# A change to a kernel

A Trainium2 kernel in raw Bass. Each change is traced through the code before it is run; then its result is given, and at the end why.

## The inputs

From the reference program:

~~~python
kernel_name = 'mk_gnn_ffn_d1_gnn_r8_cb85c2'
~~~

The reference program's inputs, by name, type and shape:

~~~text
x: float32 [384, 1024]
src: int32 [6144]
dst: int32 [6144]
edge_type_5: int32 [6144]
L0_gnn_edge_type_weights: float32 [4]
L0_gnn_wq: float32 [1024, 1024]
L0_gnn_bq: float32 [1024]
L0_gnn_wk: float32 [1024, 1024]
L0_gnn_bk: float32 [1024]
L0_gnn_wv: float32 [1024, 1024]
L0_gnn_bv: float32 [1024]
L0_gnn_wiq: float32 [1024, 1024]
L0_gnn_biq: float32 [1024]
L0_gnn_wik: float32 [1024, 1024]
L0_gnn_bik: float32 [1024]
L0_gnn_wiv: float32 [1024, 1024]
L0_gnn_biv: float32 [1024]
L0_gnn_wo: float32 [1024, 1024]
L0_gnn_bo: float32 [1024]
L0_ffn_q_w: float32 [1024, 1024]
L0_ffn_k_w: float32 [1024, 1024]
L0_ffn_v_w: float32 [64, 1024, 128]
L0_ffn_o_w: float32 [64, 128, 1024]
L0_ffn_sel_v_w: float32 [64, 1024]
L0_ffn_sel_o_w: float32 [64, 1024]
L0_ffn_route_scale: float32 [1]
~~~

## The kernel

This version passes the check below. Parts that the changes do not touch are left out, as marked.

~~~python
import concourse.bass as bass
from concourse import mybir
from contextlib import ExitStack
P = 128
N = 384
NT = N // P
D = 1024
KT = D // P
HALF = D // 2
EDGES = 6144
CHUNKS = EDGES // P
GD = 64
PAIRS = D // P
FH = 8
FE = 8
GROUPS = 2 * FH
# ... lines 17 to 19 left out
NO_EDGE = -(2.0 ** 120)
RING = 3
U_PAIR = 3 * PAIRS
U_WO = U_PAIR + 3 * PAIRS
U_ROUTER = U_WO + 8
U_HEAD = U_ROUTER + 1
HEAD_UNITS = 10
BODY_UNITS = 18
U_LOOP = U_HEAD + HEAD_UNITS
# ... lines 29 to 34 stand in the diff
        self.sem, self.n, self.turns = sem, 0, 0
    def add(self, instruction):
        instruction.then_inc(self.sem, 1)
        self.n += 1
    def value(self):
        return self.turns + self.n
    def enter(self, turn, per_turn):
        self.start, self.per_turn = self.n, per_turn
        self.turns = turn * per_turn
# ... lines 44 to 46 left out
def gnn_switch_kernel(nc, x_in, units, biases, bo, edge_type_weights, route_scale, edge_cols, src_row, dst_row, out):
    fp32, f32r, bf16 = mybir.dt.float32, mybir.dt.float32r, mybir.dt.bfloat16
    fp16, int32 = mybir.dt.float16, mybir.dt.int32
    ALU, ACT, AX = mybir.AluOpType, mybir.ActivationFunctionType, mybir.AxisListType.X
    ctx = ExitStack()
    with ctx:
        def sb(name, shape, dt):
            return ctx.enter_context(nc.sbuf_tensor(name, shape, dt))
        def sem(name):
            return ctx.enter_context(nc.semaphore(name))
        w_raw = sb("w_raw", [P, RING, D], fp32)
        w_hi = sb("w_hi", [P, RING, D], f32r)
        w_lo = sb("w_lo", [P, RING, D], f32r)
        hT_hi, hT_lo = sb("hT_hi", [P, KT, N], f32r), sb("hT_lo", [P, KT, N], f32r)
# ... lines 61 to 63 left out
        oT_hi, oT_lo = hT_hi, hT_lo
        gc_hi, gc_lo = qT_hi, qT_lo
        q2_hi, q2_lo = sb("q2_hi", [P, N], f32r), sb("q2_lo", [P, N], f32r)
        k2_hi, k2_lo = sb("k2_hi", [P, N], f32r), sb("k2_lo", [P, N], f32r)
        v2_hi, v2_lo = sb("v2_hi", [P, NT, 2 * P], f32r), sb("v2_lo", [P, NT, 2 * P], f32r)
        pT_hi, pT_lo = sb("pT_hi", [P, NT, N], f32r), sb("pT_lo", [P, NT, N], f32r)
        x = sb("x", [P, NT, D], fp32)
        mask8 = sb("mask8", [P, NT, N], fp32)
        v2T = sb("v2T", [P, N], fp32)
        gates = sb("gates", [P, NT, GROUPS * FE], fp32)
        scratch = sb("scratch", [P, 6144], fp32)
        normed = scratch[:, 3072:6144].rearrange("p (t d) -> p t d", t=NT)
# ... lines 76 to 78 left out
        counts = scratch[:, 0:NT * N].rearrange("p (t n) -> p t n", t=NT)
        types = scratch[:, 1152:2304].bitcast(int32)
        picked = scratch[:, 2304:3456]
        S = scratch[:, 0:6 * N].rearrange("p (t n) -> p t n", t=6)
        route = scratch[:, 0:3072].rearrange("p (a g e) -> p a g e", a=8, e=FE)
        gate_rows = scratch[:, 0:3072].rearrange("p (e n) -> p e n", e=FE)
        F = scratch[:, 3072:3072 + NT * N].rearrange("p (t n) -> p t n", t=NT)
        gated = scratch[:, 4224:4224 + 2 * N].rearrange("p (b n) -> p b n", b=2)
        context = scratch[:, 4992:4992 + N]
        v_sum = scratch[:, 5376:5376 + N].rearrange("p (t d) -> p t d", t=NT)
        gateT = scratch[0:FH * FE, 5760:5760 + N]
# ... lines 90 to 97 left out
        bias = sb("bias", [P, 6, KT], fp32)
# ... lines 99 to 106 left out
        w8 = sb("w8", [P, 4], fp32)
# ... lines 108 to 113 left out
        mx = sb("mx", [P, 6], fp32)
        neg_mx = sb("neg_mx", [P, 6], fp32)
        row_sum = sb("row_sum", [P, 6], fp32)
        inv_sum = sb("inv_sum", [P, 6], fp32)
        holds = sb("holds", [P, 6], fp32)
        best = sb("best", [P, 6, 3 * GROUPS], fp32)
        v_gate = sb("v_gate", [P, NT, FE], fp32)
        bank = [ctx.enter_context(nc.psum_tensor(f"bank{i}", [P, 512], fp32)) for i in range(8)]
# ... lines 122 to 128 stand in the diff
        qkv_hi_done, qkv_lo_done = sem("qkv_hi_done"), sem("qkv_lo_done")
        rows_landed, keys_made = sem("rows_landed"), sem("keys_made")
        hot_ready, hot_used, counts_done = sem("hot_ready"), sem("hot_used"), sem("counts_done")
        etw_abs_ready, etw_exp, etw_exp1, etw_log = (sem("etw_abs_ready"), sem("etw_exp"), sem("etw_exp1"),
                                                     sem("etw_log"))
        v2_cleared, mask_ready, dve_step = sem("v2_cleared"), sem("mask_ready"), sem("dve_step")
        q2_hi_done, q2_lo_done, k2_hi_done, k2_lo_done = (sem("q2_hi_done"), sem("q2_lo_done"), sem("k2_hi_done"),
                                                          sem("k2_lo_done"))
        v2T_ready, v2_back, v2_hi_done, v2_lo_done = (sem("v2T_ready"), sem("v2_back"), sem("v2_hi_done"),
                                                      sem("v2_lo_done"))
        scores_done, max_ready, exp_done, norm_done = (sem("scores_done"), sem("max_ready"), sem("exp_done"),
                                                       sem("norm_done"))
        probs_T, pT_hi_done, pT_lo_done = sem("probs_T"), sem("pT_hi_done"), sem("pT_lo_done")
        pair_out_first, pair_out = sem("pair_out_first"), sem("pair_out")
        oT_hi_done, oT_lo_done, bo_added = sem("oT_hi_done"), sem("oT_lo_done"), sem("bo_added")
        router_exp, gates_ready, gates_T, gateT_ready = (sem("router_exp"), sem("gates_ready"), sem("gates_T"),
                                                         sem("gateT_ready"))
        gates_stored, rows_ready = sem("gates_stored"), sem("rows_ready")
        fq_hi_done, fq_lo_done, fk_hi_done, fk_lo_done = (sem("fq_hi_done"), sem("fq_lo_done"), sem("fk_hi_done"),
                                                          sem("fk_lo_done"))
        v_gated, fv_hi_done, fv_lo_done = sem("v_gated"), sem("fv_hi_done"), sem("fv_lo_done")
        f_scores, f_max, f_exp, f_norm = sem("f_scores"), sem("f_max"), sem("f_exp"), sem("f_norm")
        f_probs_T, f_pT_hi, f_pT_lo = sem("f_probs_T"), sem("f_pT_hi"), sem("f_pT_lo")
        f_context, context_ready = sem("f_context"), sem("context_ready")
        gated_ready, gc_hi_done, gc_lo_done, out_added = (sem("gated_ready"), sem("gc_hi_done"), sem("gc_lo_done"),
                                                          sem("out_added"))
        out_stored = sem("out_stored")
        bo_row = scratch[:, 0:D]
        x_tiles = x_in.rearrange("(t p) d -> p t d", p=P)
        out_tiles = out.rearrange("(t p) d -> p t d", p=P)
        block = ctx.enter_context(nc.Block())
# ... lines 160 to 166 stand in the diff
                for s in range(RING):
                    sp.wait_ge(lo_ready, turn * RING + (s - RING + 1))
                    sp.dma_start(w_raw[:, s, :], units[turn * RING + s]).then_inc(raw_landed[s], 16)
            for f in range(2):
                for t in range(NT):
                    sp.wait_ge(out_added, 6 * FH + NT * f + t + 1)
                    sp.dma_start(out_tiles[:, t, f * HALF:(f + 1) * HALF],
                                 x[:, t, f * HALF:(f + 1) * HALF]).then_inc(out_stored, 16)
            sp.wait_ge(out_stored, 16 * 2 * NT)
        @block.gpsimd
        def _(pool):
# ... lines 178 to 192 left out
            pool.iota(iota_i[:], pattern=[[1, N]], base=0, channel_multiplier=0).then_inc(pool_consts, 1)
            pool.iota(chunk_base[:], pattern=[[4, CHUNKS]], base=32, channel_multiplier=0).then_inc(pool_consts, 1)
# ... lines 195 to 201 left out
            pool.affine_select(out=eye_self[:], in_=eye_self[:], compare_op=ALU.not_equal, fill=2.0 ** (30 - 127),
                               base=0, pattern=[[-1, P]], channel_multiplier=1).then_inc(pool_consts, 1)
# ... lines 204 to 215 left out
        def _(act):
            n_consts = 0
            for dst, src in ((bias[:], biases), (edge[:], edge_cols),
                             (etw[:], edge_type_weights.partition_broadcast(P)),
                             (rs[:], route_scale.partition_broadcast(P))):
                act.dma_start(dst, src).then_inc(consts_landed, 16)
                n_consts += 1
            act.dma_start(bo_row, bo.partition_broadcast(P)).then_inc(bo_landed, 16)
            def hi_at(base, step, per):
                first, turn = base
                u = first + step
                s = u % RING
                landed = 16 * (u // RING + 1)
                act.wait_ge(raw_landed[s], turn * (16 * per // RING) + landed)
                act.wait_ge(unit_used, turn * per + (u - (RING - 1)))
                act.activation(w_hi[:, s, :], w_raw[:, s, :], ACT.Copy).then_inc(hi_ready, 1)
            def hi_fixed(u, fresh=False):
                s = u % RING
                act.wait_ge(raw_landed[s], 16 * (u // RING + 1))
                if not fresh:
                    act.wait_ge(unit_used, u - (RING - 1))
                act.activation(w_hi[:, s, :], w_raw[:, s, :], ACT.Copy).then_inc(hi_ready, 1)
# ... lines 238 to 244 stand in the diff
            act.activation(etw_abs[:], w8[:], ACT.Ln).then_inc(etw_log, 1)
            hi_fixed(0, fresh=True)
            hi_fixed(1, fresh=True)
            hi_fixed(2, fresh=True)
            hT_his(0)
            def load_rows(piece_words):
                act.dma_start(rows[:, 0, :], src_row[piece_words].partition_broadcast(P)).then_inc(rows_landed, 16)
                act.dma_start(rows[:, 1, :], dst_row[piece_words].partition_broadcast(P)).then_inc(rows_landed, 16)
            act.wait_ge(bo_added, 1)
            load_rows(0)
            with act.Fori(0, PAIRS) as j:
                for i, dst in enumerate((qT_hi, kT_hi, vT_hi)):
                    act.wait_ge(unit_used, j * 3 + i + 1)
                    act.activation(dst[:, j, :], bank[i][:, 0:N], ACT.Identity,
                                   bias=bias[:, i, bass.ds(j, 1)]).then_inc(qkv_hi_done, 1)
# ... lines 260 to 262 left out
            def q2_hi_of(turn, b):
                act.wait_ge(unit_used, U_PAIR + 1 + turn * 3)
                act.activation(q2_hi[:], bank[6][:, 0:N], ACT.Identity, bias=b).then_inc(q2_hi_done, 1)
            def k2_hi_of(turn, b):
                act.wait_ge(unit_used, U_PAIR + 2 + turn * 3)
                act.activation(k2_hi[:], bank[6][:, 0:N], ACT.Identity, bias=b).then_inc(k2_hi_done, 1)
            def v2_hi_of(pair):
                act.wait_ge(v2_back, pair + 1)
                act.activation(v2_hi.rearrange("p t (a d) -> p t a d", a=2)[:, :, :, 0:GD],
                               bank[7][:, 0:N].rearrange("p (t a d) -> p t a d", t=NT, a=2),
                               ACT.Copy).then_inc(v2_hi_done, 1)
            def pT_hi_of(pair, head):
                for m in range(NT):
# ... lines 276 to 278 left out
                    act.activation(pT_hi[:, m, :], bank[NT * head + m][:, 0:N], ACT.Copy).then_inc(pT_hi_done, 1)
# ... lines 280 to 285 left out
            def oT_hi_of(pair, at):
                act.wait_ge(pair_out, pair + 1)
                act.activation(oT_hi[:, at, :], bank[7][:, 0:N], ACT.Copy).then_inc(oT_hi_done, 1)
# ... lines 289 to 291 left out
            hi_fixed(U_PAIR + 4)
            exp_of(0, 0)
            exp_of(0, 1)
            with act.Fori(1, PAIRS) as j:
                hi_at((U_PAIR, j), 2, 3)
                q2_hi_of(j, bias[:, 3, bass.ds(j, 1)])
                v2_hi_of(j - 1)
                pT_hi_of(j - 1, 0)
                hi_at((U_PAIR, j), 3, 3)
# ... lines 301 to 308 stand in the diff
            pT_hi_of(PAIRS - 1, 0)
            pT_hi_of(PAIRS - 1, 1)
            oT_hi_of(PAIRS - 1, PAIRS - 1)
            for u in range(U_WO + 3, U_ROUTER + 3):
                hi_fixed(u)
            hT_his(KT)
            act.wait_ge(unit_used, U_ROUTER + 1)
            act.activation(route[:, 0].rearrange("p g e -> p (g e)"), bank[0][:, 0:N], ACT.Exp,
                           scale=-1.0).then_inc(router_exp, 1)
            def f_hi_of(dst, b, done, need):
                act.wait_ge(unit_used, need)
                act.activation(dst[:], bank[b][:, 0:N], ACT.Copy).then_inc(done, 1)
# ... lines 321 to 358 stand in the diff
                context_of(h - 1)
# ... lines 360 to 377 stand in the diff
                f_pT_hi_of(h)
                for i in range(17, 20):
                    hi_at(base, i, BODY_UNITS)
            hi_fixed(U_LAST + 2)
            context_of(FH - 1)
            for e in range(FE):
                gc_hi_of(FH - 1, e)
                if e in (3, 7):
                    hi_fixed(U_LAST + 3 + e // 4)
# ... lines 387 to 389 left out
        def _(dve):
            step = Tally(dve_step)
            def settled():
                dve.wait_ge(step.sem, step.value())
            dve.wait_ge(consts_landed, 16 * 4)
            dve.scalar_tensor_tensor(etw_abs[:], etw[:], -1.0, etw[:], ALU.mult, ALU.max).then_inc(etw_abs_ready, 1)
            def layer_stats(t, f):
                step.add(dve.bn_stats(stats[:, t, f, :], x[:, t, f * HALF:(f + 1) * HALF]))
            def layer_apply():
                settled()
                for t in range(NT):
                    step.add(dve.bn_aggr(moments[:, t, :], stats[:, t].rearrange("p f s -> p (f s)")))
                settled()
                dve.tensor_scalar(var_eps[:], moments[:, :, 1], EPS, None, ALU.add).then_inc(var_ready, 1)
            def layer_write(turn):
                dve.wait_ge(rstd_ready, turn + 1)
                for t in range(NT):
                    dve.tensor_scalar(normed[:, t, :], x[:, t, :], moments[:, t, 0:1], rstd[:, t:t + 1],
                                      ALU.subtract, ALU.mult).then_inc(normed_ready, 1)
# ... lines 409 to 418 stand in the diff
            dve.wait_ge(etw_exp, 1)
            dve.tensor_scalar(w8[:], w8[:], 1.0, None, ALU.add).then_inc(etw_exp1, 1)
            layer_write(0)
            hT_los(0)
            dve.wait_ge(etw_log, 1)
            step.add(dve.scalar_tensor_tensor(w8[:], etw[:], 0.0, etw_abs[:], ALU.max, ALU.add))
            settled()
            step.add(dve.tensor_scalar(w8[:], w8[:], 8.0, None, ALU.mult))
            dve.wait_ge(bo_landed, 16)
            dve.wait_ge(normed_ready, NT)
            for t in range(NT):
                last = dve.tensor_tensor(x[:, t, :], x[:, t, :], bo_row, ALU.add)
                if t < NT - 1:
                    step.add(last)
            last.then_inc(bo_added, 1)
# ... lines 434 to 455 left out
            with dve.Fori(0, PAIRS) as j:
                step.enter(j, 5)
                dve.wait_ge(rows_landed, j * 32 + 32)
                dve.scalar_tensor_tensor(keys.rearrange("p c q -> p (c q)"), rows[:, 0, :], float(N), rows[:, 1, :],
                                         ALU.mult, ALU.add).then_inc(keys_made, 1)
# ... lines 461 to 470 left out
                settled()
                qkv_lo_of(j, 0, qT_lo, qT_hi)
                dve.wait_ge(hot_used, j + 1)
                for c in range(PIECE):
                    dve.tensor_scalar(hot[:, 0, c, :], iota[:], now[:, c, 1:2], weight[:, c:c + 1], ALU.is_equal,
                                      ALU.mult).then_inc(hot_ready, 1)
                    dve.tensor_scalar(hot[:, 1, c, :], iota[:], now[:, c, 2:3], None,
                                      ALU.is_equal).then_inc(hot_ready, 1)
                qkv_lo_of(j, 1, kT_lo, kT_hi)
# ... lines 480 to 503 stand in the diff
                else:
                    dve.scalar_tensor_tensor(dst, src, b, hi.bitcast(fp32), ALU.add, ALU.subtract).then_inc(done, 1)
            def v2_lo_of(pair):
                dve.wait_ge(v2_hi_done, pair + 1)
                split_lo(v2_lo.rearrange("p t (a d) -> p t a d", a=2)[:, :, :, 0:GD],
                         bank[7][:, 0:N].rearrange("p (t a d) -> p t a d", t=NT, a=2),
                         v2_hi.rearrange("p t (a d) -> p t a d", a=2)[:, :, :, 0:GD], None, v2_lo_done)
# ... lines 511 to 514 left out
            def max_of(pair, head):
                for t in range(NT):
# ... lines 517 to 519 left out
                    dve.wait_ge(mask_ready, 1)
# ... lines 521 to 524 left out
                dve.tensor_scalar(neg_mx[:, NT * head:NT * head + NT], mx[:, NT * head:NT * head + NT], -1.0, None,
                                  ALU.mult).then_inc(max_ready, 1)
            def norm_of(pair, head):
# ... lines 528 to 531 left out
                for c in range(NT * head, NT * head + NT):
                    dve.tensor_scalar(S[:, c, :], S[:, c, :], inv_sum[:, c:c + 1], None,
                                      ALU.mult).then_inc(norm_done, 1)
            def v2T_of(pair, b):
                dve.wait_ge(unit_used, pair * 3 + (U_PAIR + 3))
                dve.tensor_scalar(v2T[:], bank[7][:, 0:N], b, None, ALU.add).then_inc(v2T_ready, 1)
            def q2_lo_of(pair, b):
                dve.wait_ge(q2_hi_done, pair + 1)
                split_lo(q2_lo[:], bank[6][:, 0:N], q2_hi[:], b, q2_lo_done)
            def k2_lo_of(pair, b):
                dve.wait_ge(k2_hi_done, pair + 1)
                split_lo(k2_lo[:], bank[6][:, 0:N], k2_hi[:], b, k2_lo_done)
            def oT_lo_of(pair, at):
# ... lines 545 to 551 stand in the diff
            norm_of(0, 1)
            v2T_of(0, bias[:, 5, 0:1])
            with dve.Fori(1, PAIRS) as j:
                step.enter(j - 1, 14)
                q2_lo_of(j, bias[:, 3, bass.ds(j, 1)])
                v2_lo_of(j - 1)
                pT_lo_of(j - 1, 0)
                k2_lo_of(j, bias[:, 4, bass.ds(j, 1)])
# ... lines 560 to 571 left out
            for f in range(2):
                dve.wait_ge(unit_used, U_WO + 4 * f + 4)
                for t in range(NT):
                    dve.tensor_tensor(x[:, t, f * HALF:(f + 1) * HALF], bank[3 * f + t][:, 0:HALF],
                                      x[:, t, f * HALF:(f + 1) * HALF], ALU.add).then_inc(out_added, 1)
                dve.wait_ge(out_added, NT * f + NT)
# ... lines 578 to 613 left out
            settled()
            step.add(dve.tensor_tensor(scale1, top1, rank, ALU.mult))
            step.add(dve.tensor_tensor(scale2, top2, rank, ALU.mult))
            settled()
            step.add(dve.tensor_scalar(best[:, 4:6, :], best[:, 4:6, :], rs[:, 0:1], None, ALU.mult))
            settled()
            step.add(dve.tensor_tensor(pick1, pick1, spread(scale1), ALU.mult))
            step.add(dve.tensor_tensor(pick2, pick2, spread(scale2), ALU.mult))
# ... lines 622 to 656 stand in the diff
            def f_norm_of(head):
                dve.wait_ge(f_exp, head * NT + NT)
                step.add(dve.reciprocal(inv_sum[:, 0:NT], row_sum[:, 0:NT]))
                settled()
                for t in range(NT):
                    dve.tensor_scalar(F[:, t, :], F[:, t, :], inv_sum[:, t:t + 1], None,
                                      ALU.mult).then_inc(f_norm, 1)
# ... lines 664 to 673 stand in the diff
                    dve.wait_ge(rows_ready, head * 16 + 16)
                if e >= 2:
                    dve.wait_ge(gc_lo_done, head * FE + e - 1)
                dve.tensor_tensor(gated[:, e % 2, :], context, gate_rows[:, e, :], ALU.mult).then_inc(gated_ready, 1)
            def gc_lo_of(head, e):
                dve.wait_ge(gc_hi_done, head * FE + e + 1)
                split_lo(gc_lo[:, e, :], gated[:, e % 2, :], gc_hi[:, e, :], None, gc_lo_done)
            def gate_contexts(head):
                gate_context(head, 0)
                for e in range(FE):
                    if e + 1 < FE:
                        gate_context(head, e + 1)
                    gc_lo_of(head, e)
# ... lines 687 to 711 stand in the diff
                f_pT_lo_of(h)
                add_out(h - 1, 1, h * BODY_UNITS + (U_LOOP - BODY_UNITS + 18))
            step.leave(FH - 1)
            gate_contexts(FH - 1)
            dve.wait_ge(out_added, FH * 6)
            add_out(FH - 1, 0, U_LAST + 4)
            add_out(FH - 1, 1, U_LAST + 8)
        @block.tensor
        def _(pe):
            def three(dst, a_hi, a_lo, b_hi, b_lo, first, last):
                pe.matmul(dst, a_hi, b_hi, start=first, stop=False)
                pe.matmul(dst, a_hi, b_lo, start=False, stop=False)
                return pe.matmul(dst, a_lo, b_hi, start=False, stop=last)
            def column_unit(u, s, dst, b_hi, b_lo):
                pe.wait_ge(lo_ready, u + 1)
                for k in range(KT):
                    c = slice(k * P, (k + 1) * P)
# ... lines 729 to 742 stand in the diff
                return pe.transpose(dst, src, ident[:])
# ... lines 744 to 753 stand in the diff
            def self_edges(first):
                for t in range(NT):
                    last = pe.matmul(bank[3 + t][:, 0:N], eye_self[:],
                                     eye_wide[:, (2 - t) * P:(5 - t) * P], start=first, stop=not first)
                return last
            self_edges(True).then_inc(hot_used, 1)
            pe.wait_ge(hT_lo_done, KT)
            with pe.Fori(0, PAIRS) as j:
                for i in range(3):
                    column_unit(j * 3 + i, i, bank[i], hT_hi, hT_lo)
                for c in range(PIECE):
                    pe.wait_ge(hot_ready, j * (2 * PIECE) + 2 * c + 2)
                    for t in range(NT):
                        last = pe.matmul(bank[3 + t][:, 0:N], hot[:, 0, c, t * P:(t + 1) * P], hot[:, 1, c, :],
                                         start=False, stop=False)
                last.then_inc(hot_used, 1)
                pe.wait_ge(qkv_lo_done, j * 3 + 3)
            self_edges(False).then_inc(counts_done, 1)
            def scores_of(pair, head):
# ... lines 773 to 776 left out
                for t in range(NT):
                    tok = slice(t * P, (t + 1) * P)
                    three(bank[NT * head + t][:, 0:N], q2_hi[p, tok], q2_lo[p, tok], k2_hi[p, :], k2_lo[p, :], True,
                          True).then_inc(scores_done, 1)
            def probs_of(pair, head):
                pe.wait_ge(norm_done, pair * 6 + NT * head + NT)
                for m in range(NT):
                    for t in range(NT):
                        last = turn(bank[NT * head + m][:, t * P:(t + 1) * P],
                                    S[:, NT * head + t, m * P:(m + 1) * P])
                    last.then_inc(probs_T, 1)
            def values_back(pair):
                pe.wait_ge(v2T_ready, pair + 1)
                for t in range(NT):
                    last = turn(bank[7][:, t * P:(t + 1) * P], v2T[:, t * P:(t + 1) * P])
                last.then_inc(v2_back, 1)
            def attend(pair, head):
# ... lines 794 to 796 left out
                for m in range(NT):
                    pe.wait_ge(pT_lo_done, pair * 6 + NT * head + m + 1)
                    last = three(bank[7][:, 0:N], v2_hi[:, m, c], v2_lo[:, m, c], pT_hi[:, m, :], pT_lo[:, m, :],
# ... lines 800 to 808 left out
            with pe.Fori(1, PAIRS) as j:
# ... lines 810 to 821 left out
                column_unit(j * 3 + (U_PAIR + 2), 2, bank[7], vT_hi, vT_lo)
            values_back(PAIRS - 1)
            probs_of(PAIRS - 1, 0)
            attend(PAIRS - 1, 0)
            probs_of(PAIRS - 1, 1)
            attend(PAIRS - 1, 1)
            pe.wait_ge(oT_lo_done, PAIRS)
# ... lines 829 to 835 stand in the diff
            for t in range(NT):
                tok = slice(t * P, (t + 1) * P)
                for k in range(KT):
                    c = slice(k * P, (k + 1) * P)
                    s = U_ROUTER % RING
# ... lines 841 to 909 stand in the diff
    import concourse.bacc as bacc
    from concourse.bass_utils import run_bass_kernel_spmd
    a = {name: np.asarray(value) for name, value in inputs.items()}
    g = {name[len("L0_gnn_"):]: v for name, v in a.items() if name.startswith("L0_gnn_")}
    f = {name[len("L0_ffn_"):]: v for name, v in a.items() if name.startswith("L0_ffn_")}
    def column_units(w):
        o = w.shape[0] // P
# ... lines 917 to 954 left out
~~~

## The check

Each version is built for the chip and then run in the instruction-level simulator with its race detector on. The run must end, and the outputs must be finite and agree with the reference within bounds. A version can fail by a data race, a semaphore race, a deadlock, NaN or inf, wrong values, a read of memory that it has not written, or a refusal by the build. The simulator fills memory that was never written with NaN and refuses most reads of bytes that still belong to an earlier tile.

## Change 1, to the kernel above

~~~diff
--- before.py
+++ after.py
@@ -29,6 +29,13 @@
 U_LAST = U_LOOP + (FH - 1) * BODY_UNITS
 UNITS = U_LAST + 8
 assert UNITS % RING == 0 and U_ROUTER % RING == 2 and BODY_UNITS % RING == 0
+LN_BANKS = (6, 7, 0, 1)
+QF, KF = 0, 1
+VF = ((2, 3, 4), (0, 1, 2))
+SF = (5, 6, 7)
+TF = (0, 1, 2)
+OF = ((3, 4, 5), (6, 7, 3))
+CF = 4
 PIECE = CHUNKS // PAIRS
 class Tally:
     def __init__(self, sem):
@@ -122,7 +129,8 @@
         gate_rows_dram = nc.dram_tensor("gate_rows_scratch", (FH * FE, N), fp32).ap()
         raw_landed = [sem(f"raw_landed{s}") for s in range(RING)]
         hi_ready, lo_ready, unit_used = sem("hi_ready"), sem("lo_ready"), sem("unit_used")
-        x_landed, consts_landed, bo_landed = sem("x_landed"), sem("consts_landed"), sem("bo_landed")
+        x_landed = [sem(f"x_landed{t}") for t in range(NT)]
+        consts_landed, bo_landed = sem("consts_landed"), sem("bo_landed")
         pool_consts, pool_step, dve_consts = sem("pool_consts"), sem("pool_step"), sem("dve_consts")
         var_ready, rstd_ready, normed_ready = sem("var_ready"), sem("rstd_ready"), sem("normed_ready")
         normed_T, hT_hi_done, hT_lo_done = sem("normed_T"), sem("hT_hi_done"), sem("hT_lo_done")
@@ -160,7 +168,7 @@
         @block.sync
         def _(sp):
             for t in range(NT):
-                sp.dma_start(x[:, t, :], x_tiles[:, t, :]).then_inc(x_landed, 16)
+                sp.dma_start(x[:, t, :], x_tiles[:, t, :]).then_inc(x_landed[t], 16)
             for s in range(RING):
                 sp.dma_start(w_raw[:, s, :], units[s]).then_inc(raw_landed[s], 16)
             with sp.Fori(1, UNITS // RING) as turn:
@@ -238,7 +246,7 @@
             def hT_his(base):
                 for k in range(KT):
                     act.wait_ge(normed_T, base + k + 1)
-                    act.activation(hT_hi[:, k, :], bank[6 + k % 2][:, 0:N], ACT.Copy).then_inc(hT_hi_done, 1)
+                    act.activation(hT_hi[:, k, :], bank[LN_BANKS[k % 4]][:, 0:N], ACT.Copy).then_inc(hT_hi_done, 1)
             act.wait_ge(etw_abs_ready, 1)
             act.activation(w8[:], etw_abs[:], ACT.Exp, scale=-1.0).then_inc(etw_exp, 1)
             act.wait_ge(etw_exp1, 1)
@@ -301,8 +309,8 @@
                 k2_hi_of(j, bias[:, 4, bass.ds(j, 1)])
                 hi_at((U_PAIR, j), 4, 3)
                 pT_hi_of(j - 1, 1)
+                oT_hi_of(j - 1, j - 1)
                 exp_of(j, 0)
-                oT_hi_of(j - 1, j - 1)
                 exp_of(j, 1)
             hi_fixed(U_WO + 2)
             v2_hi_of(PAIRS - 1)
@@ -321,38 +329,41 @@
             def f_exp_of(head):
                 for t in range(NT):
                     act.wait_ge(f_max, head * NT + t + 1)
-                    act.activation(F[:, t, :], bank[(6, 7, 0)[t]][:, 0:N], ACT.Exp, bias=neg_mx[:, t:t + 1],
+                    act.activation(F[:, t, :], bank[SF[t]][:, 0:N], ACT.Exp, bias=neg_mx[:, t:t + 1],
                                    scale=FFN_SCALE, accum_out=row_sum[:, t:t + 1]).then_inc(f_exp, 1)
             def fv_hi_of(head):
                 act.wait_ge(v_gated, head * 6 + 6)
                 act.activation(v2_hi[:, :, 0:P], v_sum, ACT.Copy).then_inc(fv_hi_done, 1)
-            def f_pT_hi_of(head):
+            def f_pT_hi_of(head, banks=TF):
                 for m in range(NT):
                     act.wait_ge(f_probs_T, head * NT + m + 1)
-                    act.activation(pT_hi[:, m, :], bank[m][:, 0:N], ACT.Copy).then_inc(f_pT_hi, 1)
+                    act.activation(pT_hi[:, m, :], bank[banks[m]][:, 0:N], ACT.Copy).then_inc(f_pT_hi, 1)
             def context_of(head):
                 act.wait_ge(f_context, head + 1)
-                act.activation(context, bank[7][:, 0:N], ACT.Copy).then_inc(context_ready, 1)
+                act.activation(context, bank[CF][:, 0:N], ACT.Copy).then_inc(context_ready, 1)
             def gc_hi_of(head, e):
                 act.wait_ge(gated_ready, head * FE + e + 1)
                 act.activation(gc_hi[:, e, :], gated[:, e % 2, :], ACT.Copy).then_inc(gc_hi_done, 1)
             hi_fixed(U_HEAD + 2)
-            act.wait_ge(gateT_ready, 1)
-            act.dma_start(gate_rows_dram, gateT).then_inc(gates_stored, 16)
             hi_fixed(U_HEAD + 3)
-            f_hi_of(q2_hi, 6, fq_hi_done, U_HEAD + 1)
+            f_hi_of(q2_hi, QF, fq_hi_done, U_HEAD + 1)
             hi_fixed(U_HEAD + 4)
-            f_hi_of(k2_hi, 7, fk_hi_done, U_HEAD + 2)
-            act.wait_ge(gates_stored, 16)
+            f_hi_of(k2_hi, KF, fk_hi_done, U_HEAD + 2)
             def load_gate_rows(head):
                 act.dma_start(gate_rows,
                               gate_rows_dram[bass.ds(head * FE, FE), :].partition_broadcast(P)).then_inc(rows_ready, 16)
+            for i in range(3, 7):
+                hi_fixed(U_HEAD + i + 2)
+            act.wait_ge(gateT_ready, 1)
+            act.dma_start(gate_rows_dram, gateT).then_inc(gates_stored, 16)
+            f_exp_of(0)
+            hi_fixed(U_HEAD + 9)
+            act.wait_ge(gates_stored, 16)
             load_gate_rows(0)
-            for i in range(3, HEAD_UNITS):
-                hi_fixed(U_HEAD + i + 2)
-            f_exp_of(0)
+            hi_fixed(U_HEAD + 10)
+            hi_fixed(U_HEAD + 11)
             fv_hi_of(0)
-            f_pT_hi_of(0)
+            f_pT_hi_of(0, OF[0])
             with act.Fori(1, FH) as h:
                 base = (U_LOOP - BODY_UNITS, h)
                 hi_at(base, 2, BODY_UNITS)
@@ -360,18 +371,19 @@
                 for e in range(4):
                     gc_hi_of(h - 1, e)
                 hi_at(base, 3, BODY_UNITS)
-                f_hi_of(q2_hi, 6, fq_hi_done, h * BODY_UNITS + (U_LOOP - BODY_UNITS + 1))
+                f_hi_of(q2_hi, QF, fq_hi_done, h * BODY_UNITS + (U_LOOP - BODY_UNITS + 1))
                 gc_hi_of(h - 1, 4)
                 gc_hi_of(h - 1, 5)
                 hi_at(base, 4, BODY_UNITS)
-                f_hi_of(k2_hi, 7, fk_hi_done, h * BODY_UNITS + (U_LOOP - BODY_UNITS + 2))
+                f_hi_of(k2_hi, KF, fk_hi_done, h * BODY_UNITS + (U_LOOP - BODY_UNITS + 2))
                 gc_hi_of(h - 1, 6)
                 gc_hi_of(h - 1, 7)
                 load_gate_rows(h)
-                for i in range(5, 13):
+                for i in range(5, 9):
                     hi_at(base, i, BODY_UNITS)
                 f_exp_of(h)
-                hi_at(base, 13, BODY_UNITS)
+                for i in range(9, 14):
+                    hi_at(base, i, BODY_UNITS)
                 fv_hi_of(h)
                 for i in range(14, 17):
                     hi_at(base, i, BODY_UNITS)
@@ -409,10 +421,10 @@
             def hT_los(base):
                 for k in range(KT):
                     dve.wait_ge(hT_hi_done, base + k + 1)
-                    dve.tensor_tensor(hT_lo[:, k, :], bank[6 + k % 2][:, 0:N], hT_hi[:, k, :].bitcast(fp32),
+                    dve.tensor_tensor(hT_lo[:, k, :], bank[LN_BANKS[k % 4]][:, 0:N], hT_hi[:, k, :].bitcast(fp32),
                                       ALU.subtract).then_inc(hT_lo_done, 1)
             for t in range(NT):
-                dve.wait_ge(x_landed, 16 * NT)
+                dve.wait_ge(x_landed[t], 16)
                 for f in range(2):
                     layer_stats(t, f)
             layer_apply()
@@ -480,24 +492,6 @@
                 qkv_lo_of(j, 2, vT_lo, vT_hi)
                 dve.wait_ge(hot_ready, j * (2 * PIECE) + 2 * PIECE)
             step.leave(PAIRS)
-            dve.wait_ge(rows_landed, 32 * (PAIRS + 1))
-            dve.wait_ge(counts_done, 1)
-            for t in range(NT):
-                step.add(dve.tensor_copy(counts[:, t, :], bank[3 + t][:, 0:N]))
-            settled()
-            flat = counts.rearrange("p t n -> p (t n)")
-            mask_flat = mask8[:].rearrange("p t n -> p (t n)")
-            step.add(dve.tensor_scalar(types, flat.bitcast(int32), 23, 3, ALU.logical_shift_right, ALU.bitwise_and))
-            step.add(dve.tensor_scalar(mask_flat, flat, 0.0, NO_EDGE, ALU.is_equal, ALU.mult))
-            settled()
-            for k in range(4):
-                step.add(dve.tensor_scalar(picked, types, float(k), w8[:, k:k + 1], ALU.is_equal, ALU.mult))
-                settled()
-                last = dve.tensor_tensor(mask_flat, mask_flat, picked, ALU.add)
-                if k < 3:
-                    step.add(last)
-                    settled()
-            last.then_inc(mask_ready, 1)
             def split_lo(dst, src, hi, b, done):
                 if b is None:
                     dve.tensor_tensor(dst, src, hi.bitcast(fp32), ALU.subtract).then_inc(done, 1)
@@ -545,7 +539,25 @@
                 dve.wait_ge(oT_hi_done, pair + 1)
                 split_lo(oT_lo[:, at, :], bank[7][:, 0:N], oT_hi[:, at, :], None, oT_lo_done)
             q2_lo_of(0, bias[:, 3, 0:1])
+            dve.wait_ge(rows_landed, 32 * (PAIRS + 1))
+            dve.wait_ge(counts_done, 1)
+            for t in range(NT):
+                step.add(dve.tensor_copy(counts[:, t, :], bank[3 + t][:, 0:N]))
+            settled()
+            flat = counts.rearrange("p t n -> p (t n)")
+            mask_flat = mask8[:].rearrange("p t n -> p (t n)")
+            step.add(dve.tensor_scalar(types, flat.bitcast(int32), 23, 3, ALU.logical_shift_right, ALU.bitwise_and))
+            step.add(dve.tensor_scalar(mask_flat, flat, 0.0, NO_EDGE, ALU.is_equal, ALU.mult))
+            settled()
             k2_lo_of(0, bias[:, 4, 0:1])
+            for k in range(4):
+                step.add(dve.tensor_scalar(picked, types, float(k), w8[:, k:k + 1], ALU.is_equal, ALU.mult))
+                settled()
+                last = dve.tensor_tensor(mask_flat, mask_flat, picked, ALU.add)
+                if k < 3:
+                    step.add(last)
+                    settled()
+            last.then_inc(mask_ready, 1)
             max_of(0, 0)
             max_of(0, 1)
             norm_of(0, 0)
@@ -622,35 +634,32 @@
             settled()
             dve.tensor_tensor(gates[:].rearrange("p t (g e) -> p (t g) e", e=FE), pick1, pick2,
                               ALU.add).then_inc(gates_ready, 1)
-            dve.wait_ge(gates_T, 1)
-            dve.tensor_copy(gateT, bank[1][0:FH * FE, 0:N]).then_inc(gateT_ready, 1)
             def f_lo_of(dst, hi, b, hi_done, lo_done, head):
                 dve.wait_ge(hi_done, head + 1)
                 split_lo(dst[:], bank[b][:, 0:N], hi[:], None, lo_done)
             def gate_copy(head):
                 step.add(dve.tensor_copy(v_gate[:], gates[:, :, bass.ds(head * FE, FE)]))
-            def gate_values(head, unit_end):
-                for g in range(2):
-                    dve.wait_ge(unit_used, unit_end + 4 * g)
-                    for e in range(4):
-                        settled()
-                        for t in range(NT):
-                            src = bank[3 * g + t][:, e * P:(e + 1) * P]
-                            col = v_gate[:, t, 4 * g + e:4 * g + e + 1]
-                            if g == 0 and e == 0:
-                                ins = dve.tensor_scalar(v_sum[:, t, :], src, col, None, ALU.mult)
-                            else:
-                                ins = dve.scalar_tensor_tensor(v_sum[:, t, :], src, col, v_sum[:, t, :], ALU.mult,
-                                                               ALU.add)
-                            if e < 3:
-                                step.add(ins)
-                            else:
-                                ins.then_inc(v_gated, 1)
-                    dve.wait_ge(v_gated, head * 6 + 3 * g + 3)
+            def gate_values(head, g, need):
+                dve.wait_ge(unit_used, need)
+                for e in range(4):
+                    settled()
+                    for t in range(NT):
+                        src = bank[VF[g][t]][:, e * P:(e + 1) * P]
+                        col = v_gate[:, t, 4 * g + e:4 * g + e + 1]
+                        if g == 0 and e == 0:
+                            ins = dve.tensor_scalar(v_sum[:, t, :], src, col, None, ALU.mult)
+                        else:
+                            ins = dve.scalar_tensor_tensor(v_sum[:, t, :], src, col, v_sum[:, t, :], ALU.mult,
+                                                           ALU.add)
+                        if e < 3:
+                            step.add(ins)
+                        else:
+                            ins.then_inc(v_gated, 1)
+                dve.wait_ge(v_gated, head * 6 + 3 * g + 3)
             def f_max_of(head):
                 for t in range(NT):
                     dve.wait_ge(f_scores, head * NT + t + 1)
-                    step.add(dve.tensor_reduce(mx[:, t:t + 1], bank[(6, 7, 0)[t]][:, 0:N], AX, ALU.max))
+                    step.add(dve.tensor_reduce(mx[:, t:t + 1], bank[SF[t]][:, 0:N], AX, ALU.max))
                     settled()
                     dve.tensor_scalar(neg_mx[:, t:t + 1], mx[:, t:t + 1], -FFN_SCALE, None,
                                       ALU.mult).then_inc(f_max, 1)
@@ -664,10 +673,10 @@
             def fv_lo_of(head):
                 dve.wait_ge(fv_hi_done, head + 1)
                 split_lo(v2_lo[:, :, 0:P], v_sum, v2_hi[:, :, 0:P], None, fv_lo_done)
-            def f_pT_lo_of(head):
+            def f_pT_lo_of(head, banks=TF):
                 for m in range(NT):
                     dve.wait_ge(f_pT_hi, head * NT + m + 1)
-                    split_lo(pT_lo[:, m, :], bank[m][:, 0:N], pT_hi[:, m, :], None, f_pT_lo)
+                    split_lo(pT_lo[:, m, :], bank[banks[m]][:, 0:N], pT_hi[:, m, :], None, f_pT_lo)
             def gate_context(head, e):
                 if e == 0:
                     dve.wait_ge(context_ready, head + 1)
@@ -687,25 +696,29 @@
             def add_out(head, f, need):
                 dve.wait_ge(unit_used, need)
                 for t in range(NT):
-                    dve.tensor_tensor(x[:, t, f * HALF:(f + 1) * HALF], bank[3 + t][:, 0:HALF],
+                    dve.tensor_tensor(x[:, t, f * HALF:(f + 1) * HALF], bank[OF[f][t]][:, 0:HALF],
                                       x[:, t, f * HALF:(f + 1) * HALF], ALU.add).then_inc(out_added, 1)
             gate_copy(0)
-            f_lo_of(q2_lo, q2_hi, 6, fq_hi_done, fq_lo_done, 0)
-            f_lo_of(k2_lo, k2_hi, 7, fk_hi_done, fk_lo_done, 0)
-            gate_values(0, U_HEAD + 6)
+            f_lo_of(q2_lo, q2_hi, QF, fq_hi_done, fq_lo_done, 0)
+            f_lo_of(k2_lo, k2_hi, KF, fk_hi_done, fk_lo_done, 0)
+            dve.wait_ge(gates_T, 1)
+            dve.tensor_copy(gateT, bank[QF][0:FH * FE, 0:N]).then_inc(gateT_ready, 1)
+            gate_values(0, 0, U_HEAD + 6)
             f_max_of(0)
             f_norm_of(0)
+            gate_values(0, 1, U_HEAD + 10)
             fv_lo_of(0)
-            f_pT_lo_of(0)
+            f_pT_lo_of(0, OF[0])
             with dve.Fori(1, FH) as h:
                 step.enter(h - 1, 1 + 18 + 3 + 1)
                 gate_copy(h)
                 gate_contexts(h - 1)
-                f_lo_of(q2_lo, q2_hi, 6, fq_hi_done, fq_lo_done, h)
-                f_lo_of(k2_lo, k2_hi, 7, fk_hi_done, fk_lo_done, h)
-                gate_values(h, h * BODY_UNITS + (U_LOOP - BODY_UNITS + 6))
+                f_lo_of(q2_lo, q2_hi, QF, fq_hi_done, fq_lo_done, h)
+                f_lo_of(k2_lo, k2_hi, KF, fk_hi_done, fk_lo_done, h)
+                gate_values(h, 0, h * BODY_UNITS + (U_LOOP - BODY_UNITS + 6))
                 f_max_of(h)
                 f_norm_of(h)
+                gate_values(h, 1, h * BODY_UNITS + (U_LOOP - BODY_UNITS + 10))
                 fv_lo_of(h)
                 dve.wait_ge(out_added, h * 6)
                 add_out(h - 1, 0, h * BODY_UNITS + (U_LOOP - BODY_UNITS + 14))
@@ -729,14 +742,16 @@
                     last = three(dst[:, 0:N], w_hi[:, s, c], w_lo[:, s, c], b_hi[:, k, :], b_lo[:, k, :], k == 0,
                                  k == KT - 1)
                 last.then_inc(unit_used, 1)
-            def row_unit(u, s, banks, a_hi, a_lo, i):
+            def row_unit(u, s, banks, a_hi, a_lo, i, third=None):
                 pe.wait_ge(lo_ready, u + 1)
                 for kk in range(2):
                     c = slice(kk * HALF, (kk + 1) * HALF)
                     for t in range(NT):
                         tok = slice(t * P, (t + 1) * P)
                         k = 2 * i + kk
-                        last = three(bank[banks + t][:, 0:HALF], a_hi[:, k, tok], a_lo[:, k, tok], w_hi[:, s, c],
+                        if third and t == 2 and k == 0:
+                            pe.wait_ge(*third)
+                        last = three(bank[banks[t]][:, 0:HALF], a_hi[:, k, tok], a_lo[:, k, tok], w_hi[:, s, c],
                                      w_lo[:, s, c], k == 0, k == KT - 1)
                 last.then_inc(unit_used, 1)
             def turn(dst, src):
@@ -744,10 +759,10 @@
             def normed_turns(base):
                 pe.wait_ge(normed_ready, NT * (base // KT) + NT)
                 for k in range(KT):
-                    if base or k >= 2:
-                        pe.wait_ge(hT_lo_done, base + k - 1 if k >= 2 else base)
+                    if k >= 4:
+                        pe.wait_ge(hT_lo_done, base + k - 3)
                     for t in range(NT):
-                        last = turn(bank[6 + k % 2][:, t * P:(t + 1) * P], normed[:, t, k * P:(k + 1) * P])
+                        last = turn(bank[LN_BANKS[k % 4]][:, t * P:(t + 1) * P], normed[:, t, k * P:(k + 1) * P])
                     last.then_inc(normed_T, 1)
             pe.wait_ge(pool_consts, 15)
             normed_turns(0)
@@ -829,7 +844,7 @@
             for f in range(2):
                 for i in range(4):
                     u = U_WO + 4 * f + i
-                    row_unit(u, u % RING, 3 * f, oT_hi, oT_lo, i)
+                    row_unit(u, u % RING, (3 * f, 3 * f + 1, 3 * f + 2), oT_hi, oT_lo, i)
             normed_turns(KT)
             pe.wait_ge(hT_lo_done, 2 * KT)
             pe.wait_ge(lo_ready, U_ROUTER + 1)
@@ -841,69 +856,69 @@
                     last = three(bank[0][:, tok], hT_hi[:, k, tok], hT_lo[:, k, tok], w_hi[:, s, c], w_lo[:, s, c],
                                  k == 0, k == KT - 1)
             last.then_inc(unit_used, 1)
-            def values_units(u, s):
-                for g in range(2):
-                    for i in range(4):
-                        v = 4 * g + i
-                        row_unit(u + v, (s + v) % RING, 3 * g, hT_hi, hT_lo, i)
+            def values_units(head, g, u, s):
+                for i in range(4):
+                    row_unit(u + 4 * g + i, (s + 4 * g + i) % RING, VF[g], hT_hi, hT_lo, i,
+                             (v_gated, head * 6 + 1) if g else None)
             def f_scores_of(head):
                 pe.wait_ge(fq_lo_done, head + 1)
                 pe.wait_ge(fk_lo_done, head + 1)
                 for t in range(NT):
                     tok = slice(t * P, (t + 1) * P)
-                    if t == 2:
-                        pe.wait_ge(v_gated, head * 6 + 1)
-                    three(bank[(6, 7, 0)[t]][:, 0:N], q2_hi[:, tok], q2_lo[:, tok], k2_hi[:], k2_lo[:], True,
+                    three(bank[SF[t]][:, 0:N], q2_hi[:, tok], q2_lo[:, tok], k2_hi[:], k2_lo[:], True,
                           True).then_inc(f_scores, 1)
-            def f_probs_of(head):
+            def f_probs_of(head, banks=TF):
                 pe.wait_ge(f_norm, head * NT + NT)
                 for m in range(NT):
-                    if m:
-                        pe.wait_ge(v_gated, head * 6 + 3)
                     for t in range(NT):
-                        last = turn(bank[m][:, t * P:(t + 1) * P], F[:, t, m * P:(m + 1) * P])
+                        last = turn(bank[banks[m]][:, t * P:(t + 1) * P], F[:, t, m * P:(m + 1) * P])
                     last.then_inc(f_probs_T, 1)
             def f_attend(head):
                 pe.wait_ge(fv_lo_done, head + 1)
                 for m in range(NT):
                     pe.wait_ge(f_pT_lo, head * NT + m + 1)
-                    last = three(bank[7][:, 0:N], v2_hi[:, m, 0:P], v2_lo[:, m, 0:P], pT_hi[:, m, :], pT_lo[:, m, :],
-                                 m == 0, m == NT - 1)
+                    last = three(bank[CF][:, 0:N], v2_hi[:, m, 0:P],
+                                 v2_lo[:, m, 0:P], pT_hi[:, m, :], pT_lo[:, m, :], m == 0, m == NT - 1)
                 last.then_inc(f_context, 1)
             def output_units(head, f, u, s):
                 for i in range(4):
                     pe.wait_ge(gc_lo_done, head * FE + 2 * i + 2)
-                    row_unit(u + i, (s + i) % RING, 3, gc_hi, gc_lo, i)
-            column_unit(U_HEAD, U_HEAD % RING, bank[6], hT_hi, hT_lo)
-            column_unit(U_HEAD + 1, (U_HEAD + 1) % RING, bank[7], hT_hi, hT_lo)
+                    row_unit(u + i, (s + i) % RING, OF[f], gc_hi, gc_lo, i,
+                             (out_added, head * 6 + 7) if f else None)
+            column_unit(U_HEAD, U_HEAD % RING, bank[QF], hT_hi, hT_lo)
+            column_unit(U_HEAD + 1, (U_HEAD + 1) % RING, bank[KF], hT_hi, hT_lo)
+            values_units(0, 0, U_HEAD + 2, (U_HEAD + 2) % RING)
+            f_scores_of(0)
             pe.wait_ge(gates_ready, 1)
             for t in range(NT):
-                last = turn(bank[1][0:FH * FE, t * P:(t + 1) * P], gates[:, t, FH * FE:2 * FH * FE])
+                last = turn(bank[QF][0:FH * FE, t * P:(t + 1) * P], gates[:, t, FH * FE:2 * FH * FE])
             last.then_inc(gates_T, 1)
             pe.wait_ge(gateT_ready, 1)
-            values_units(U_HEAD + 2, (U_HEAD + 2) % RING)
-            f_scores_of(0)
-            f_probs_of(0)
+            values_units(0, 1, U_HEAD + 2, (U_HEAD + 2) % RING)
+            pe.wait_ge(v_gated, NT)
+            f_probs_of(0, OF[0])
+            pe.wait_ge(f_pT_lo, NT)
             f_attend(0)
             with pe.Fori(1, FH) as h:
                 u = h * BODY_UNITS + (U_LOOP - BODY_UNITS)
                 s = U_LOOP % RING
-                column_unit(u, s, bank[6], hT_hi, hT_lo)
+                column_unit(u, s, bank[QF], hT_hi, hT_lo)
+                column_unit(u + 1, (s + 1) % RING, bank[KF], hT_hi, hT_lo)
                 pe.wait_ge(context_ready, h)
-                column_unit(u + 1, (s + 1) % RING, bank[7], hT_hi, hT_lo)
-                pe.wait_ge(f_pT_lo, h * NT)
                 pe.wait_ge(out_added, h * 6)
-                values_units(u + 2, (s + 2) % RING)
+                values_units(h, 0, u + 2, (s + 2) % RING)
                 f_scores_of(h)
+                values_units(h, 1, u + 2, (s + 2) % RING)
+                pe.wait_ge(v_gated, h * 6 + 3)
+                pe.wait_ge(f_exp, h * NT + NT)
+                output_units(h - 1, 0, u + 10, (s + 10) % RING)
                 pe.wait_ge(v_gated, h * 6 + 6)
-                output_units(h - 1, 0, u + 10, (s + 10) % RING)
                 f_probs_of(h)
-                pe.wait_ge(out_added, h * 6 + NT)
                 output_units(h - 1, 1, u + 14, (s + 14) % RING)
+                pe.wait_ge(out_added, h * 6 + 2)
                 f_attend(h)
             pe.wait_ge(out_added, FH * 6)
             output_units(FH - 1, 0, U_LAST, U_LAST % RING)
-            pe.wait_ge(out_added, FH * 6 + NT)
             output_units(FH - 1, 1, U_LAST + 4, (U_LAST + 4) % RING)
 def kernel(**inputs):
     import numpy as np
~~~

### Trace

1. The diff, hunk by hunk:
   - Constants: LN_BANKS (6,7,0,1), QF/KF = 0/1, VF, SF, TF, OF, CF = bank tables.
   - `x_landed` becomes three semaphores; SP increments each, DVE waits on each.
   - ACT `hT_his`: reads LN_BANKS. `oT_hi_of(j - 1, j - 1)` moves ahead of `exp_of(j, 0)`.
   - ACT FFN helpers take the new banks; the gate store and the order of `hi_fixed`/`hi_at` change.
   - DVE `hT_los`: LN_BANKS. The mask block moves behind `q2_lo_of(0, ...)` and is split around `k2_lo_of(0, ...)`.
   - DVE: the `gateT` copy moves and reads bank QF; `gate_values` is split by group; `add_out` reads OF.
   - PE: `row_unit` takes a bank tuple and an optional `third` wait; `normed_turns` loses the early wait; the FFN schedule is rebuilt on the tables.

2. x loads: `dve.wait_ge(x_landed[t], 16)` pairs with one DMA per semaphore. The Trainium skill's DMA page says only the full 16 means all data landed, and each DMA has its own semaphore. This closes.

3. LN_BANKS, first pass. k = 0..3 use banks 6, 7, 0, 1; at k = 4 the wait is `hT_lo_done >= 1`, the reader of bank 6 at k = 0; at k = 7 it is `>= 4`, bank 1. DVE reads after `hT_hi_done`, so ACT has finished with each bank. QKV units write banks 0..2 after `hT_lo_done >= KT`. Closed.

4. LN_BANKS, second pass (base = 8): k < 4 has no bank wait. Are banks 0 and 1 still held by the W_O results? DVE reads them in the `out_added` adds, then waits `NT * f + NT`, and only afterwards writes the second norm. PE waits `normed_ready >= 6`, which needs that `layer_write`. Bank 7 was read by `oT_lo`, and PE waits `oT_lo_done >= PAIRS`; bank 6's k2 reads feed the scores through earlier waits. Closed.

5. Mask move. Counts are copied from banks 3..5 before `k2_lo_of(0, ...)`, and pair 0's scores consume `k2_lo`, so they come after the copies. Bank 6 simply waits for k2's lo. `mask_ready` is still raised before `max_of(0, 0)`. The number of `step.add` calls is unchanged. Closed on the printed lines.

6. `oT_hi_of` ahead of `exp_of(j, 0)`: ACT now waits for `pair_out` of j-1 first. The PE and DVE order inside that loop is mostly left out; nothing printed makes attend of pair j-1 need exp of pair j. No cycle is shown.

7. Router to head. The router writes `bank[0][:, tok]` and its last matmul increments `unit_used` to U_ROUTER + 1. ACT then reads it: `act.wait_ge(unit_used, U_ROUTER + 1)` and `act.activation(route..., bank[0][:, 0:N], ACT.Exp...).then_inc(router_exp, 1)`. The next PE instructions are now `column_unit(U_HEAD, U_HEAD % RING, bank[QF], ...)`, where QF = 0: the same bank, the same columns 0:384, and a `start=True` matmul. Formerly the destination was bank 6, and the first later write to bank 0 came in `values_units`, after `gates_ready` (which needs the exponentials) and `gateT_ready`.

8. Does something order the read before this write? `column_unit` contains one wait, `pe.wait_ge(lo_ready, u + 1)`, with u = U_HEAD. Could that lo follow the exp? U_HEAD = U_ROUTER + 1, slot 0. ACT makes its hi in `for u in range(U_WO + 3, U_ROUTER + 3): hi_fixed(u)`, which covers U_HEAD and U_HEAD + 1 and precedes both `hT_his(KT)` and the router exp. `hi_fixed(U_HEAD)` needs `unit_used >= U_HEAD - 2`, reached before the router runs; `hi_fixed(U_HEAD + 1)` needs `U_ROUTER`, also before. The lo producer's lines are left out, but it consumes w_raw and w_hi, and the printed DVE body makes no lo in the head or loop. No printed line ties its increment to `router_exp`. So `lo_ready >= U_HEAD + 1` can already hold when the router finishes.

9. Could another PE wait cover it? Between the router's `last.then_inc(unit_used, 1)` and `column_unit(U_HEAD, ...)` the diff prints only function definitions. `pe.wait_ge(gates_ready, 1)`, which does imply the exp is finished, now stands after both column units, the first values group and the scores. `hT_lo_done >= 2 * KT` predates the router. Nothing orders ACT's read of bank 0 against PE's write of it. The Trainium skill's PSUM page says TensorE write with ScalarE read on one bank and quadrant at once is a `PSUM_COLLISION`, and that the hardware does not arbitrate. ACT is released by the router's completion, and PE goes on to this unit right behind its own router matmuls, so the overlap is the usual schedule.

10. The rest of the head. Is the gates turn into bank 0 safe? `f_scores_of(0)` has waited `fq_lo_done`, so q is consumed. VF[1] = banks 0, 1, 2: bank 0 by `gateT_ready`, bank 1 by `fk_lo_done`, bank 2 by `third` = (`v_gated`, 1), the last e = 3 read at t = 0. `f_probs_of(0, OF[0])` in 3, 4, 5: `v_gated >= 3` covers 3 and 4, `f_norm` follows the exp read of 5. Attend in bank 4 waits `f_pT_lo >= 3`. These hold.

11. Loop, h = 1 and h = 7. Values in 2, 3, 4 wait `context_ready >= h` (bank 4) and `out_added >= 6h` (6 at h = 1, 42 at h = 7; W_O supplied 6). Output f = 0 in 3, 4, 5 waits `v_gated >= 6h + 3` and `f_exp >= 3h + 3`. Output f = 1 in 6, 7, 3 has `third` = `out_added >= 6h + 1`, after bank 3 was read. Attend in bank 4 waits `6h + 2`. Probs in 0, 1, 2 wait `v_gated >= 6h + 6`. The tail's third is 49 with 48 before it. All match.

12. Deadlock in the head: ACT's `hi_fixed(U_HEAD + 8)` needs `unit_used >= U_HEAD + 6`, the end of group 0, which waits on nothing later from ACT. `gateT_ready` follows PE's gates turn after the scores. `hi_fixed(U_HEAD + 9)` needs one unit of group 1, whose hi is already made. It progresses.

13. Weighing: one fault, the unordered write of bank 0 by `column_unit(U_HEAD, ...)` against the router exponential's read. Wrong gate values could follow from it, but the race detector should meet the unordered pair first. The forecast is a data race on PSUM bank 0.

Verdict before the run: it fails with a data race (chance of passing: 4 in 100).

### Result

The version failed with a data race.

~~~text
PsumBankConflict: PSUM bank conflict (core 0): Activation READ(bank0) and the earlier PE WRITE(bank0) both use PSUM bank 0, partitions 0-31, and nothing orders them: the earlier instruction is PE instruction #2024 and engine Activation is only synchronized with PE instructions through #2022.
Prior Instruction I-2288 :  PE Matmult out=[dt.float32@bank0_set:[[512, 128], [1, 384]]] in=[dt.float32r@hT_lo_set:[[3072, 128], [1, 384]], dt.float32r@w_hi_set:[[3072, 128], [1, 128]]] start_tensor_calc=False stop_tensor_calc=False tile_size=(128, 128) tile_position=(0, 0) 
Current Instruction I-466 : ACT Activation wait:S[unit_used]>=57 out=[dt.float32@scratch_set:[[6144, 128], [1, 384]]] in=[dt.float32@bank0_set:[[512, 128], [1, 384]], 0, -1, 0] func=ActivationFunctionType.Exp  update:S[router_exp]++1
~~~

## Trying a fix

Steps 7 to 9 found this fault. The message's ACT read waits `unit_used` >= 57, which is U_ROUTER + 1 and matches PE #2022; PE #2024, with 384 columns of hT_lo, belongs to `column_unit(U_HEAD, ...)`. PE must wait for `router_exp` before that unit.

~~~diff
--- before.py
+++ after.py
@@ -886,4 +886,5 @@
                     row_unit(u + i, (s + i) % RING, OF[f], gc_hi, gc_lo, i,
                              (out_added, head * 6 + 7) if f else None)
+            pe.wait_ge(router_exp, 1)
             column_unit(U_HEAD, U_HEAD % RING, bank[QF], hT_hi, hT_lo)
             column_unit(U_HEAD + 1, (U_HEAD + 1) % RING, bank[KF], hT_hi, hT_lo)
~~~

The exponential raises `router_exp` on completion, so its read of bank 0 precedes the new write. No cycle arises: it needs only the router's `unit_used` and earlier ACT work, and `hi_fixed(U_HEAD + 1)` needs only U_ROUTER units. No count changes. Bank 1 is freed by `hT_lo_done`, and the loop's bank 0 by `f_pT_lo`. The remaining risk is a hidden fault in the pair loop, where `oT_hi_of` moved among left-out lines. Chance of passing: 88 in 100.

The patched version failed with a data race.

~~~text
RaceCondition: Single-core race (core 0)
READ(gates) without proper synchronization with prior op WRITE(gates) which is DVE instruction #581, but this READ is only synchronized with DVE instructions through #580.
Prior Instruction I-1230 : DVE TensorTensor wait:S[dve_step]>=217 out=[dt.float32@gates_set:[[384, 128], [1, 384]]] in=[dt.float32@scratch_set+768:[[6144, 128], [1, 384]], dt.float32@scratch_set+1536:[[6144, 128], [1, 384]]] op=AluOpType.add  update:S[gates_ready]++1
Current Instruction I-1231 : DVE TensorCopy out=[dt.float32@v_gate_set:[[24, 128], [1, 24]]] in=[dt.float32@gates_set:[[384, 128], [128, 3], [1, 8]]]  update:S[dve_step]++1
~~~

### A second try, on top of the first

The bank 0 fault is gone; another that it hid now shows. The prior instruction, DVE #581, is the add that writes `gates` and raises `gates_ready`. The current one is `gate_copy(0)`, whose `tensor_copy` into `v_gate` reads `gates`; DVE is synchronized only through #580. The add does not raise `dve_step`, so `settled()` could not cover it. Before the change DVE stood at `dve.wait_ge(gates_T, 1)` first, and the gates turn behind that count had waited for `gates_ready`. The change moved this wait behind `gate_copy(0)` and both `f_lo_of` calls. A repair must make DVE wait for the add. Moving the `gates_T` wait back would deadlock: the turn now follows `f_scores_of(0)`, which needs the low halves. A direct `gates_ready` wait needs nothing from PE. `gate_copy(h)` follows it.

~~~diff
--- before.py
+++ after.py
@@ -699,4 +699,5 @@
                     dve.tensor_tensor(x[:, t, f * HALF:(f + 1) * HALF], bank[OF[f][t]][:, 0:HALF],
                                       x[:, t, f * HALF:(f + 1) * HALF], ALU.add).then_inc(out_added, 1)
+            dve.wait_ge(gates_ready, 1)
             gate_copy(0)
             f_lo_of(q2_lo, q2_hi, QF, fq_hi_done, fq_lo_done, 0)
~~~

`gates_ready` is raised once, by the add directly ahead in DVE's order, so the wait always ends and orders the write before the copy. It also covers every later `gate_copy(h)`, and `dve_step` keeps its count. The moved `gateT` copy still waits for `gates_T`, and the split value groups end on `v_gated` waits. The remaining risk is a third fault later in the rebuilt head or loop, where the printed waits match. Chance of passing: 87 in 100.

The patched version passed the check.

The run bears out both waits together: the pair on bank 0 and the pair on `gates` are ordered, and no third fault appears. The patched version was not run on a chip. The patch cures both faults. It gives up the overlap of the router exponential with the first q unit; by the printed lines a router result in bank 5, which the head next writes behind `fq_lo_done`, would keep it. The change's moved mask block and `oT_hi_of` were not tested alone.

## Why change 1 failed

Two rules decide the case. The first comes from the check's PSUM message, which names bank 0, partitions 0-31: two engines that use one bank in the same 32-partition quadrant need an order. Before the change the q unit went to bank 6, and bank 0 was first rewritten after the router by `values_units`, behind `gates_ready` and `gateT_ready`.

The second comes from the next run: a DVE read of what an earlier DVE instruction wrote needs an explicit drain or a wait whose count implies that this write has finished, either directly, as with `gates_ready`, or through another engine, as `gates_T` did before the change. The Trainium skill's VectorE page agrees that the DRAIN that follows every DVE op by itself does not make such a read safe.

A chip would be exposed to `PSUM_COLLISION` or an overwritten router result, and to a stale read of `gates`.

The trace in hindsight. The forecast before the run was right. Steps 7 to 9 decided it, with the same column unit, activation, bank and wait as the message.

Step 13's "one fault" is false: there are two. Step 1 lists the moved `gateT` copy and step 10 follows it only for bank 0. No step asks about the read of `gates` by `gate_copy(0)`, which the `gates_T` wait in front of that copy had also covered. The first try's forecast missed it too and looked for a hidden fault in the pair loop.

Steps 5, 6 and 8 leaned partly on left-out lines. The result settles step 8's doubt about `lo_ready`: it does not order the pair.

To carry over. When accumulators are moved to other PSUM banks, check for each bank's new first writer that a wait at or before it in its queue implies the last read of the old contents by another engine. When a wait moves down a queue, check which same-engine reads it used to cover.
